# A change to a kernel

A Trainium2 kernel in raw Bass. Each change is traced through the code before it is run; then its result is given, and at the end why.

## The inputs

The reference program's inputs, by name, type and shape:

~~~text
L0_attn_x: float32 [8, 512, 128]
L0_attn_Wq: float32 [128, 128]
L0_attn_bq: float32 [128]
L0_attn_Wk: float32 [128, 128]
L0_attn_bk: float32 [128]
L0_attn_Wv: float32 [128, 128]
L0_attn_bv: float32 [128]
L0_attn_gamma: float32 [128]
L0_attn_beta: float32 [128]
L0_ffn_ln_scale: float32 [128]
L0_ffn_ln_bias: float32 [128]
L0_ffn_attn_w: float32 [128, 128]
L0_ffn_attn_b: float32 [128]
L0_ffn_gate_w: float32 [8, 128]
L0_ffn_w1: float32 [8, 128, 512]
L0_ffn_b1: float32 [8, 512]
L0_ffn_w2: float32 [8, 512, 128]
L0_ffn_b2: float32 [8, 128]
L0_ffn_next_w: float32 [128, 128]
L0_ffn_next_b: float32 [128]
~~~

## The kernel

This version passes the check below. Parts that the changes do not touch are left out, as marked.

~~~python
from contextlib import ExitStack
import concourse.bass as bass
from concourse import mybir
F32 = mybir.dt.float32
BF16 = mybir.dt.bfloat16
I32 = mybir.dt.int32
ALU = mybir.AluOpType
ACT = mybir.ActivationFunctionType
AX = mybir.AxisListType
P = 128
B, T, C = 8, 512, 128
HEADS, DH = 16, 8
E, HID = 8, 512
MB = 2
NT = B * T // P
TB = T // P
STEPS = B // MB
MT = NT // MB
LOADS = ((0, 2 * TB), (2 * TB, 2 * TB), (4 * TB, NT - 4 * TB))
GROUPS = ((0, 4 * TB), (4 * TB, 2 * TB), (6 * TB, 2 * TB))
FIRST = {t0 // TB: k for k, (t0, n) in enumerate(GROUPS)}
EC = T // 2
HC = HID // P
G = 4
NG = HEADS // G
PARTS = 3
VW = DH + 1
SPLIT = PARTS * PARTS * DH
MROW = SPLIT
LIVE = MROW + 1 + PARTS
BLOCK = 3
BAR_ROWS = 48
STACK = LIVE + BAR_ROWS
assert BAR_ROWS * BLOCK >= P and STACK <= P
QROWS = PARTS * DH + 1 + PARTS
BAR_KEYS = (0.0, 2.0 ** -37, 2.0 ** 13, 2.0 ** 63)
BAR_QUERIES = (-2.0 ** 62, -2.0 ** 12, -2.0 ** -38)
# ... lines 38 to 44 stand in the diff
TOP12 = -4096
class Tokens:
    def __init__(self, eng):
        self.eng, self.counts = eng, {}
    def next(self, sem, n=1):
        key = id(sem)
        count = self.counts.get(key, (sem, 0))[1] + n
        self.counts[key] = (sem, count)
        return count
    def settle(self):
        for sem, count in self.counts.values():
            self.eng.sem_inc(sem, -count)
        self.counts = {}
def rsqrt_newton(link, dve, y, t, a, steps):
    link(dve.tensor_scalar(t.bitcast(I32), a.bitcast(I32), 1, None, ALU.logical_shift_right))
    link(dve.tensor_scalar(y.bitcast(I32), t.bitcast(I32), -1, RSQRT_SEED, ALU.mult, ALU.add))
    for _ in range(steps):
        link(dve.tensor_tensor(t, y, y, ALU.mult))
        link(dve.tensor_tensor(t, t, a, ALU.mult))
        link(dve.tensor_scalar(t, t, -0.5, 1.5, ALU.mult, ALU.add))
        link(dve.tensor_tensor(y, y, t, ALU.mult))
def row_sum(link, dve, total, s16, s8, s4, s2, src):
    add = dve.tensor_tensor
    link(dve.tensor_reduce(s16, src.rearrange("p n (k l) -> p n l k", l=16), AX.X, ALU.add))
    v = s16.rearrange("p n (a b l) -> p n a b l", a=2, b=2)
    link(add(s8, v[:, :, :, 0, :], v[:, :, :, 1, :], ALU.add))
    link(add(s4, s8[:, :, 0, :], s8[:, :, 1, :], ALU.add))
    v = s4.rearrange("p n (a b) -> p n a b", b=2)
    link(add(s2, v[:, :, :, 0], v[:, :, :, 1], ALU.add))
    link(add(total, s2[:, :, 0], s2[:, :, 1], ALU.add))
# ... lines 75 to 77 left out
def build_program(nc, ctx, x, wq, wk, wv, wattn, wnext, w1, w2, cols, rows, out):
    def sb(name, shape, dt=F32, where=ctx):
        return where.enter_context(nc.sbuf_tensor(name, shape, dt))
    def sem(name):
        return ctx.enter_context(nc.semaphore(name))
    x_tiles = x.rearrange("b (n p) c -> p (b n) c", p=P)
    out_tiles = out.rearrange("b (n p) c -> p (b n) c", p=P)
    q_dram = nc.dram_tensor("q_scratch", (B, QROWS, HEADS, T), BF16, kind="Internal").ap()
    k_dram = nc.dram_tensor("k_scratch", (B, 2 * PARTS - 1, DH, HEADS, T), BF16, kind="Internal").ap()
    mask_dram = nc.dram_tensor("mask_scratch", (NT, P), BF16, kind="Internal").ap()
    x_all = sb("x_all", [P, NT, C])
    xn_all = sb("xn_all", [P, NT, C])
    gate_all = sb("gate_all", [P, NT, C])
    v_all = sb("v_all", [P, NT, HEADS * VW])
    zero_all = sb("zero_all", [P, NT])
    live_all = sb("live_all", [P, NT])
    ones_b = sb("ones_b", [PARTS, T], BF16)
    ident = sb("ident", [P, P])
    ident_b = sb("ident_b", [P, P], BF16)
    bar_q = sb("bar_q", [BAR_ROWS, T], BF16)
    bar_k = sb("bar_k", [BAR_ROWS, T], BF16)
    q_fixed = sb("q_fixed", [HEADS, 1 + PARTS, T], BF16)
    rows_sb = sb("rows_sb", [P, 4, C])
    half = sb("half", [P, 2, C])
    UNIT_DMAS = 16 * (2 * PARTS + 1)
    w1_room, w2_room = sb("w1_room", [P, E * HID]), sb("w2_room", [P, E * HC * C])
    assert NG * G * T == 2 * E * HID == 2 * E * HC * C
    w1_sb = w1_room[:, :].rearrange("p (e h) -> p e h", e=E)
    w2_sb = w2_room[:, :].rearrange("p (e j d) -> p e j d", e=E, j=HC)
    def stack_of(room):
        return room[:, :].bitcast(BF16).rearrange("p (g h t) -> p g h t", g=NG, h=G)
    q_own, k_own = sb("q_own", [P, E * HID]), sb("k_own", [P, E * HID])
# ... lines 110 to 116 stand in the diff
            n = QROWS if r == PARTS - 1 else PARTS * DH
            src = q_dram[bass.ds(b, 1), 0:n, G * g:G * g + G, :].rearrange("b r h t -> (b r) (h t)")
            sp.dma_start(qx[par][PARTS * DH * r:PARTS * DH * r + n, g].rearrange("p h t -> p (h t)"),
                         src).then_inc(stack_in[par][g], 16)
    def load_keys(sp, b, par, g):
        for r in range(PARTS):
            src = k_dram[bass.ds(b, 1), r:r + PARTS, :, G * g:G * g + G, :].rearrange("b p d h t -> (b p d) (h t)")
            sp.dma_start(kx[par][PARTS * DH * r:PARTS * DH * (r + 1), g].rearrange("p h t -> p (h t)"),
                         src).then_inc(stack_in[par][g], 16)
    def load_mask(sp, b, par, g, done):
# ... lines 127 to 138 stand in the diff
        def s1(name, shape, dt=F32):
            return sb(name, shape, dt, one)
        wq_sb, wk_sb, wv_sb = s1("wq_sb", [P, C]), s1("wk_sb", [P, C]), s1("wv_sb", [P, C])
        wattn_sb, wnext_sb = s1("wattn_sb", [P, C]), s1("wnext_sb", [P, C])
        cols_sb = s1("cols_sb", [P, cols.shape[1]])
        bq, bk, ln_scale, ln_bias, attn_b = (cols_sb[:, k:k + 1] for k in range(5))
        b2 = [cols_sb[:, 5 + e:6 + e] for e in range(E)]
        b1 = [[cols_sb[:, 5 + E + HC * e + j:6 + E + HC * e + j] for j in range(HC)] for e in range(E)]
        ones_p = s1("ones_p", [P, P], BF16)
        bias_rest = s1("bias_rest", [P, 2, C])
        bias_part = s1("bias_part", [P, PARTS, 2, C], BF16)
        bias_rows = s1("bias_rows", [P, 2, C], BF16)
# ... lines 151 to 154 left out
        cen, work = xn_all, gate_all
        quo = s1("quo", [P, TB, C])
        qhi = s1("qhi", [P, TB, C])
        qlo = s1("qlo", [P, TB, C])
        xl_st = s1("xl_st", [P, 2, TB, C])
        shift = s1("shift", [P, NT])
        xnT = s1("xnT", [P, 2, T])
        xlT = s1("xlT", [P, T])
        xaT = s1("xaT", [P, T])
        hid = s1("hid", [P, 2, HC, EC])
        eoT = s1("eoT", [P, T])
        full = s1("full", [P, 2, T])
        rest = s1("rest", [P, 2, T])
        mask_b = s1("mask_b", [P, NT], BF16)
        maskT = s1("maskT", [NT, P], BF16)
        parts = s1("parts", [P, 2, 2, PARTS, T], BF16)
        TRX, TRL, QB, KB, VB, XB, H0B = range(7)
        x_in = [sem(f"x_in{k}") for k in range(len(LOADS))]
# ... lines 173 to 196 left out
        def store_parts(sp, i, o):
            for k in range((PARTS, 2 * PARTS - 1)[o]):
                part = k_dram[i:i + 1, k] if o == 1 else q_dram[i:i + 1, DH * k:DH * k + DH]
                dst = part.rearrange("b d h t -> (b h) d t")
                sp.dma_start(dst, parts[:, i % 2, o, k % PARTS, :]).then_inc(parts_out[i % 2][o], 16)
            if o == 0:
                sp.dma_start(q_dram[i, PARTS * DH:QROWS].rearrange("r h t -> h r t"),
                             q_fixed[:, :, :]).then_inc(parts_out[i % 2][0], 16)
        with nc.Block() as block:
            @block.sync
            def _(sp):
                for k, (t0, n) in enumerate(LOADS):
                    sp.dma_start(x_all[:, t0:t0 + n, :], x_tiles[:, t0:t0 + n, :]).then_inc(x_in[k], 16)
                    if k == 0:
                        sp.dma_start(rows_sb[:, :, :],
                                     rows.unsqueeze(0).broadcast_to([P, 4, C])).then_inc(rows_in, 16)
                    if k == 1:
                        for dst, src in ((wq_sb, wq), (wk_sb, wk), (wattn_sb, wattn), (wv_sb, wv), (wnext_sb, wnext)):
                            sp.dma_start(dst[:, :], src).then_inc(w_in, 16)
                        sp.dma_start(cols_sb[:, :], cols).then_inc(w_in, 16)
                sp.dma_start(w1_sb, w1.rearrange("e d h -> d e h")).then_inc(w_ffn_in, 16)
                sp.dma_start(w2_sb.rearrange("p e j d -> p (e j) d"),
                             w2.rearrange("e (j p) d -> p (e j) d", p=P)).then_inc(w_ffn_in, 16)
                tok = Tokens(sp)
                for i in range(B - 1):
                    sp.wait_ge(low_ready, tok.next(low_ready))
                    for o in range(2):
# ... lines 224 to 230 stand in the diff
            @block.gpsimd
            def _(pool):
                pool.memset(ident[:, :], 0.0).then_inc(blank, 1)
                pool.memset(ident_b[:, :], 0.0).then_inc(blank, 1)
                pool.memset(ones_p[:, :], 1.0).then_inc(blank, 1)
                pool.memset(ones_b[:, :], 1.0).then_inc(blank, 1)
                pool.memset(bias_rows[:, :, :], 0.0).then_inc(blank, 1)
                pool.memset(q_fixed[:, :, :], 0.0).then_inc(blank, 1)
                pool.wait_ge(blank, 6)
# ... lines 240 to 245 left out
                pool.sem_inc(consts, 2)
                chain = [0]
                def link(ins):
                    chain[0] += 1
                    ins.then_inc(pool_self, 1)
                    pool.wait_ge(pool_self, chain[0])
# ... lines 252 to 257 left out
                for p in range(PARTS):
                    on_p = slice(32 * p, 32 * p + 1)
                    link(pool.tensor_copy(bias_rows[on_p, :, :], bias_part[on_p, p]))
                pool.sem_inc(bias_ready, 1)
                def below(bar, k, value, sign=1):
                    link(pool.affine_select(out=bar[:, 0:P], in_=bar[:, 0:P], compare_op=ALU.is_ge, fill=value,
                                            base=-k * sign, pattern=[[sign, P]], channel_multiplier=-BLOCK * sign))
                def bar_rows():
# ... lines 266 to 272 left out
                    for bar in (bar_k, bar_q):
                        ins = pool.tensor_copy(bar[:, P:T].rearrange("p (n t) -> p n t", t=P),
                                               bar[:, 0:P].unsqueeze(1).broadcast_to([BAR_ROWS, TB - 1, P]))
                    link(ins)
                    pool.sem_inc(bars_ready, 1)
                bar_rows()
                tt = pool.tensor_tensor
                def second_roots(group):
                    at = slice(group[0], group[0] + group[1])
                    for _ in range(3):
                        link(tt(t2[:, at], y2[:, at], y2[:, at], ALU.mult))
                        link(tt(t2[:, at], t2[:, at], v2[:, at], ALU.mult))
                        link(pool.tensor_scalar(t2[:, at], t2[:, at], -0.5, 1.5, ALU.mult, ALU.add))
                        link(tt(y2[:, at], y2[:, at], t2[:, at], ALU.mult))
                    if group == GROUPS[0]:
# ... lines 288 to 294 left out
                def first_roots(tok, group):
                    at = slice(group[0], group[0] + group[1])
                    a_, y_, t_, u_, s_, sh_, sl_, rem_ = (v[:, at] for v in (a, y, t, t3, s, sh, sl, rem))
                    pool.wait_ge(seeds_ready, tok.next(seeds_ready))
                    for _ in range(3):
                        link(tt(t_, y_, y_, ALU.mult))
                        link(tt(t_, t_, a_, ALU.mult))
                        link(pool.tensor_scalar(t_, t_, -0.5, 1.5, ALU.mult, ALU.add))
# ... lines 303 to 308 left out
                    link(tt(t_, t_, t_, ALU.add))
# ... lines 310 to 314 left out
                    link(tt(s_, s_, t_, ALU.add))
                def root_halves(group):
                    at = slice(group[0], group[0] + group[1])
                    halves(s[:, at], sh[:, at], sl[:, at], t[:, at], t3[:, at])
                    pool.sem_inc(roots_ready, 1)
                def totals(tok, i):
                    at = slice(TB * i, TB * i + TB)
                    pool.wait_ge(lanes_ready, tok.next(lanes_ready))
                    v = s16[:, at, :].rearrange("p n (a b l) -> p n a b l", a=2, b=2)
                    link(tt(s8[:, at, :, :], v[:, :, :, 0, :], v[:, :, :, 1, :], ALU.add))
                    link(tt(s4[:, at, :], s8[:, at, 0, :], s8[:, at, 1, :], ALU.add))
                    v = s4[:, at, :].rearrange("p n (a b) -> p n a b", b=2)
                    link(tt(s2[:, at, :], v[:, :, :, 0], v[:, :, :, 1], ALU.add))
                    link(tt(rem[:, at], s2[:, at, 0], s2[:, at, 1], ALU.add))
                    link(pool.tensor_scalar(shift[:, at], rem[:, at], -1.0 / C, None, ALU.mult))
                    link(tt(shift[:, at], shift[:, at], y2[:, at], ALU.mult))
                    pool.sem_inc(sums_ready, 1)
                tok = Tokens(pool)
                for i in range(B):
                    if i == 0:
                        pool.wait_ge(seeds_ready, tok.next(seeds_ready))
                    if i in FIRST:
                        second_roots(GROUPS[FIRST[i]])
                    totals(tok, i)
                    if i == 2:
                        root_halves(GROUPS[1])
                    if i == 5:
                        root_halves(GROUPS[2])
                    if i == 1:
                        first_roots(tok, GROUPS[1])
                    if i == 4:
                        first_roots(tok, GROUPS[2])
# ... lines 347 to 349 left out
                for g in range(NG):
                    load_mask(pool, 0, 0, g, mask_in)
                pool.wait_ge(mask_in, 16 * NG)
                for g in range(NG):
                    pool.sem_inc(stack_in[0][g], 16)
                pool.sem_inc(blank, -10)
            @block.vector
            def _(dve):
                chain = [0]
                def link(ins):
                    chain[0] += 1
                    ins.then_inc(dve_self, 1)
                    dve.wait_ge(dve_self, chain[0])
                tt = dve.tensor_tensor
                def means(group):
                    at = slice(group[0], group[0] + group[1])
# ... lines 366 to 376 stand in the diff
                    link(tt(var[:, at], win[:, at, 0], win[:, at, 1], ALU.add))
                    link(tt(var[:, at], var[:, at], win[:, at, 2], ALU.add))
                    link(tt(var[:, at], var[:, at], win[:, at, 3], ALU.add))
                    link(dve.tensor_scalar(a[:, at], var[:, at], 1.0 / C, 1e-5, ALU.mult, ALU.add))
                    link(dve.tensor_scalar(v2[:, at], var[:, at], (1.0 + 1e-5) / C, 1e-5 * 1e-5, ALU.mult, ALU.add))
                def seeds(group):
                    at = slice(group[0], group[0] + group[1])
                    both, bits, first = small[:, 2:4, at], small[:, 6:8, at], small[:, 4:6, at]
                    link(dve.tensor_scalar(bits.bitcast(I32), both.bitcast(I32), 1, None, ALU.logical_shift_right))
                    link(dve.tensor_scalar(first.bitcast(I32), bits.bitcast(I32), -1, RSQRT_SEED, ALU.mult, ALU.add))
                    dve.sem_inc(seeds_ready, 1)
                def roots(group):
                    at = slice(group[0], group[0] + group[1])
                    a_, y_, t_, s_, sh_, sl_, r_, nr_, rem_ = (v[:, at] for v in (a, y, t, s, sh, sl, r, nr, rem))
                    seeds(group)
                    for _ in range(3):
                        link(tt(t_, y_, y_, ALU.mult))
                        link(tt(t_, t_, a_, ALU.mult))
                        link(dve.tensor_scalar(t_, t_, -0.5, 1.5, ALU.mult, ALU.add))
# ... lines 396 to 402 left out
                    link(dve.scalar_tensor_tensor(out=rem_, in0=t_, scalar=-2.0, in1=rem_, op0=ALU.mult, op1=ALU.add))
# ... lines 404 to 406 left out
                    link(dve.scalar_tensor_tensor(out=s_, in0=t_, scalar=0.5, in1=s_, op0=ALU.mult, op1=ALU.add))
# ... lines 408 to 411 left out
                    dve.sem_inc(root_done, 1)
                def inverses(tok, group):
                    at = slice(group[0], group[0] + group[1])
# ... lines 415 to 417 left out
                def quotients(i):
                    tiles = slice(TB * i, TB * i + TB)
                    cu, wu = cen[:, tiles, :], work[:, tiles, :]
                    link(tt(quo[:, :, :], cu, r[:, tiles].unsqueeze(2).broadcast_to([P, TB, C]), ALU.mult))
                    link(dve.tensor_scalar(qhi[:, :, :].bitcast(I32), quo[:, :, :].bitcast(I32), TOP12, None, ALU.bitwise_and))
                    link(tt(qlo[:, :, :], quo[:, :, :], qhi[:, :, :], ALU.subtract))
                    for in0, by, in1, op, dst in (
                            (qhi, sh, cu, ALU.subtract, wu), (qlo, sh, wu, ALU.add, wu),
                            (qhi, sl, wu, ALU.add, wu), (qlo, sl, wu, ALU.add, wu),
                            (wu, nr, quo, ALU.add, xn_all[:, tiles, :])):
# ... lines 428 to 432 left out
                    dve.sem_inc(xn_ready, 1)
                def sums(i):
                    tiles = slice(TB * i, TB * i + TB)
                    dve.tensor_reduce(s16[:, tiles, :], xn_all[:, tiles, :].rearrange("p n (k l) -> p n l k", l=16),
                                      AX.X, ALU.add).then_inc(lanes_ready, 1)
                def masks():
                    dve.wait_ge(sums_ready, B)
                    link(dve.tensor_scalar(zero_all[:, :], rem[:, :], 0.0, None, ALU.is_equal))
                    link(dve.tensor_scalar(live_all[:, :], zero_all[:, :], -1.0, 1.0, ALU.mult, ALU.add))
                    dve.tensor_scalar(mask_b[:, :], zero_all[:, :], -BIG, None, ALU.mult).then_inc(mask_ready, 1)
                def rests(tok, i):
                    dve.wait_ge(split_ready, tok.next(split_ready, 2))
                    tt(rest[:, :, :], full[:, :, :], parts[:, i % 2, :, 0, :], ALU.subtract).then_inc(rest_ready, 1)
                    dve.wait_ge(rest_ready, i + 1)
                def lows(tok, i):
                    dve.wait_ge(mid_ready, tok.next(mid_ready))
                    tt(parts[:, i % 2, :, 2, :], rest[:, :, :], parts[:, i % 2, :, 1, :],
                       ALU.subtract).then_inc(low_ready, 1)
# ... lines 451 to 464 stand in the diff
                    if i in FIRST and i > 0:
                        inverses(tok, GROUPS[FIRST[i]])
                    quotients(i)
# ... lines 468 to 480 stand in the diff
                lows(tok, B - 1)
                link(dve.memset(banks[:, OT, :], 0.0))
                dve.wait_ge(rows_in, 16)
                link(dve.tensor_scalar(half[:, :, :], rows_sb[:, 2:4, :], 0.5, None, ALU.mult))
            @block.scalar
            def _(act):
                act.wait_ge(w_in, 16 * 6)
                act.wait_ge(consts, 1)
                act.sem_inc(vb_free, 1)
                for s in range(2):
                    act.sem_inc(parts_out[s][0], 16 * STORES[0])
                    act.sem_inc(parts_out[s][1], 16 * STORES[1])
# ... lines 493 to 509 left out
                def gelu_out(tok, i):
                    act.wait_ge(next_done, tok.next(next_done))
                    act.activation(gate_all[:, TB * i:TB * i + TB, :].rearrange("p n c -> p (n c)"), banks[:, VB, :],
                                   ACT.Gelu).then_inc(vb_free, 1)
                    if i < B - 1:
# ... lines 515 to 527 left out
                def values_out(tok, i):
                    act.wait_ge(v_done, tok.next(v_done))
                    at = slice(TB * i, TB * i + TB)
# ... lines 531 to 542 left out
                for i in range(B):
                    n, last = i % STEPS, i == B - 1
# ... lines 545 to 548 left out
                    if last:
# ... lines 550 to 561 left out
                    if last:
                        mids(tok, i)
                    if not last:
# ... lines 565 to 570 left out
                    if not last:
# ... lines 572 to 575 left out
            def _(pe):
# ... lines 577 to 605 left out
                def bias_first(row):
                    return mm(banks[:, VB, :], ones_p[:, :],
                              bias_rows[:, row:row + 1, :].broadcast_to([P, TB, C]), start=True, stop=False)
                def hold(n):
                    for _ in range(n):
                        mm(banks[:, TRX, :], ones_p[:, :], bias_rows[:, 0:1, :].broadcast_to([P, TB, C]),
# ... lines 612 to 628 left out
                for i in range(B):
# ... lines 630 to 632 left out
                    if i == B - 1:
# ... lines 634 to 655 left out
                    if i < B - 1:
                        hold(LATE_ROWS.get(i + 1, 0))
# ... lines 658 to 660 left out
                    if i < B - 1:
                        attn_product(tok, i + 1)
                hold(IDLE_PRODUCTS)
    with ExitStack() as two:
        def s2b(name, shape, dt=F32):
            return sb(name, shape, dt, two)
        SCHUNKS = ([(3, (h,)) for h in range(G)] + [(2, (h,)) for h in range(G)]
                   + [(1, (0, 1)), (1, (2, 3)), (0, tuple(range(G)))])
        KCHUNKS = ([((0, (h,)),) for h in range(G)] + [((2, (0, 1)),), ((2, (2, 3)),)]
                   + [((1, (h,)), (3, (h,))) for h in range(G)])
# ... lines 671 to 673 left out
        for c, parts_of in enumerate(KCHUNKS):
            at = c * T
            for k, heads in parts_of:
                for h in heads:
                    KPLACE[k, h] = at
                    at += T - P * k
            assert at == (c + 1) * T
        UNITS = B * NG
# ... lines 682 to 687 left out
        vg = s2b("vg", [P, NG, TB, G, VP])
        pt = s2b("pt", [P, NK * T])
        mx = s2b("mx", [P, 2, G, TB])
        mneg = s2b("mneg", [P, 2, G * TB])
        mparts = s2b("mparts", [P, 2, P], BF16)
        mT = s2b("mT", [PARTS * G * TB, 2, P], BF16)
        ots = s2b("ots", [P, T])
        rec = s2b("rec", [P, TB, G, 2])
        att = s2b("att", [P, TB, C])
        res = s2b("res", [P, TB, C])
        seed = s2b("seed", [P, 2, TB])
        newton = s2b("newton", [P, TB])
# ... lines 700 to 705 stand in the diff
        mrow_in = [sem("mrow_in0"), sem("mrow_in1")]
        s_done, s_free = sem("s_done"), sem("s_free")
        mparts_ready, mt_done, mT_ready = (sem(n) for n in ("mparts_ready", "mt_done", "mT_ready"))
        st_done, exp_done = sem("st_done"), sem("exp_done")
        early_free, late_free = sem("early_free"), sem("late_free")
        ot_done, ots_ready, otr_done = sem("ot_done"), sem("ots_ready"), sem("otr_done")
        dve_self, act_self, pool_self = sem("dve_self2"), sem("act_self2"), sem("pool_self2")
        stats_ready, res_free, out_ready, out_stored = (sem(n) for n in (
            "stats_ready", "res_free", "out_ready", "out_stored"))
        tanh_ready, gate_free = sem("tanh_ready"), sem("gate_free")
        factors_ready, half_out = sem("factors_ready"), sem("half_out")
        with nc.Block() as block:
            @block.sync
            def _(sp):
                def maxima(tok, par, g):
                    sp.wait_ge(mT_ready, tok.next(mT_ready))
                    sp.dma_start(qx[par][MROW + 1:LIVE, g].rearrange("p h (n t) -> p (h n) t", t=P),
# ... lines 723 to 727 left out
                def batch(tok, b):
                    par, last = b % 2, b == B - 1
                    if b == B - 3:
                        for s in range(2):
                            for o in range(2):
                                sp.wait_ge(parts_out[s][o], 16 * STORES[o] * (B // 2 + 1))
                    for g in range(NG):
                        if g < NG - 1:
                            maxima(tok, par, g + 1)
# ... lines 737 to 743 stand in the diff
                        store(tok, b - 1)
                        for k in range(0, TB, 2):
                            sp.wait_ge(half_out, k // 2 + 1)
                            sp.dma_start(out_tiles[:, b * TB + k:b * TB + k + 2, :],
                                         mixed[:, k:k + 2, :]).then_inc(out_stored, 16)
                        sp.wait_ge(out_stored, 16 * (B - 1) + 32)
                def store(tok, b):
                    sp.wait_ge(out_ready, tok.next(out_ready))
# ... lines 752 to 761 stand in the diff
            @block.gpsimd
            def _(pool):
                tt = pool.tensor_tensor
                chain = [0]
                def link(ins):
                    chain[0] += 1
                    ins.then_inc(pool_self, 1)
                    pool.wait_ge(pool_self, chain[0])
                def maxima(u):
                    pool.wait_ge(s_free, released(u))
                    part = [mparts[:, u % 2, G * TB * p:G * TB * (p + 1)] for p in range(PARTS)]
# ... lines 773 to 777 left out
                def values_in(b, g):
                    pool.tensor_copy(vg[:, g, :, :, VW * (g % 2):VW * (g % 2 + 1)],
                                     v_all[:, b * TB:b * TB + TB, G * VW * g:G * VW * (g + 1)].rearrange(
                                         "p n (h w) -> p n h w", w=VW))
                def normalise(tok):
                    var, y = seed[:, 0], seed[:, 1]
                    pool.wait_ge(stats_ready, tok.next(stats_ready))
                    for _ in range(3):
                        link(tt(newton[:, :], y, y, ALU.mult))
                        link(tt(newton[:, :], newton[:, :], var, ALU.mult))
                        link(pool.tensor_scalar(newton[:, :], newton[:, :], -0.5, 1.5, ALU.mult, ALU.add))
                        link(tt(y, y, newton[:, :], ALU.mult))
                    link(tt(mix[:, 0], res[:, :, :], aggr[:, :, 0:1].broadcast_to([P, TB, C]), ALU.subtract))
# ... lines 791 to 800 stand in the diff
                def mix_out(b):
                    at = bass.ds(b * TB, TB)
                    link(tt(mix[:, 0], mix[:, 1], gate[:, :, :], ALU.mult))
                    pool.sem_inc(gate_free, 1)
                    if b > 0:
                        pool.wait_ge(out_stored, 16 * b)
# ... lines 807 to 816 stand in the diff
                    for g in range(NG):
                        if not (last and g >= NG - 2):
                            maxima(NG * b + g + 2)
                        if g == 0 and not first:
                            values_in(b, NG - 1)
                        if g > 0 and not last:
                            values_in(b + 1, g - 1)
                        if g == 0 and not first:
                            gate_in(tok, b - 1)
                        if g == 1 and not first:
# ... lines 827 to 837 stand in the diff
                link(pool.memset(mparts[:, :, :], 0.0))
                tok = Tokens(pool)
                for u in range(2):
                    maxima(u)
                for b in range(B):
                    batch(tok, b)
            @block.vector
            def _(dve):
                chain = [0]
                def link(ins):
                    chain[0] += 1
                    ins.then_inc(dve_self, 1)
                    dve.wait_ge(dve_self, chain[0])
# ... lines 851 to 860 left out
                def attended(tok, pair):
                    dve.wait_ge(otr_done, tok.next(otr_done))
                    v = banks[:, S0 + slots[0] % SLOTS, :].rearrange("p (n j w) -> p n j w", n=TB, j=G)[
                        :, :, :, 0:VP].rearrange("p n j (u w) -> p n j u w", u=2)
                    link(dve.reciprocal(rec[:, :, :, :], v[:, :, :, :, DH]))
                    for u in range(2):
                        at = G * DH * (2 * pair + u)
                        ins = tt(att[:, :, at:at + G * DH].rearrange("p n (j d) -> p n j d", d=DH), v[:, :, :, u, 0:DH],
                                 rec[:, :, :, u].unsqueeze(3).broadcast_to([P, TB, G, DH]), ALU.mult)
                    ins.then_inc(s_free, 1)
                    slots[0] += 1
# ... lines 872 to 886 stand in the diff
                        dve.wait_ge(s_free, SLOTS + slots[0])
                        for k in range(TB):
                            at = b * TB + k
                            ins = dve.scalar_tensor_tensor(out=res[:, k, :], in0=att[:, k, :],
                                                           scalar=live_all[:, at:at + 1], in1=xn_all[:, at, :],
                                                           op0=ALU.mult, op1=ALU.add)
                        link(ins)
                    if piece == 1:
                        for k in range(TB):
                            ins = dve.bn_stats(stats[:, k, :], res[:, k, :])
# ... lines 897 to 901 left out
                    if piece == 3:
                        link(dve.tensor_scalar(seed[:, 0], aggr[:, :, 1], 1e-8, None, ALU.add))
                        rsqrt_newton(link, dve, seed[:, 1], bits[:, :], seed[:, 0], 0)
                        dve.sem_inc(stats_ready, 1)
                def batch(tok, b):
                    first, last = b == 0, b == B - 1
                    for g in range(NG):
                        for c in range(NS):
                            if not (last and g >= NG - 2):
# ... lines 911 to 913 left out
                            if c == 6 and g == 0 and not first:
                                attended(tok, 1)
                            if not first:
# ... lines 917 to 919 left out
                    if last:
# ... lines 921 to 925 left out
                dve.sem_inc(s_free, SLOTS)
                dve.sem_inc(res_free, 1)
# ... lines 928 to 931 left out
                for b in range(B):
                    batch(tok, b)
            @block.scalar
            def _(act):
                places = [0]
                def bank():
                    places[0] += 1
                    return ST0 + (places[0] - 1) % RING
                def maxima(tok, u):
                    act.wait_ge(mt_done, tok.next(mt_done))
                    act.activation(mT[:, u % 2, :], banks[:, bank(), :].bitcast(BF16)[0:PARTS * G * TB, 0:P],
                                   ACT.Copy).then_inc(exp_done, 1)
# ... lines 944 to 951 stand in the diff
                    act.activation(ots[:, :], banks[:, OT, :], ACT.Copy).then_inc(ots_ready, 1)
                def batch(tok, b):
                    first, last = b == 0, b == B - 1
                    for g in range(NG):
                        for j in range(NK):
                            if j == 0 and not (first and g == 0):
                                act.wait_ge(early_free, tok.next(early_free))
                            if j == EARLY[1] and g % 2 == 1:
                                act.wait_ge(late_free, tok.next(late_free))
                            act.wait_ge(st_done, tok.next(st_done))
                            act.activation(pt[:, T * j:T * j + T], banks[:, bank(), :],
                                           ACT.Exp, scale=SCALE).then_inc(exp_done, 1)
                            if j == 3 and g % 2 == 0 and not (first and g == 0):
                                output(tok)
                            if j == 3 and not (last and g == NG - 1):
# ... lines 967 to 973 stand in the diff
                act.sem_inc(exp_done, RING)
                act.sem_inc(gate_free, 1)
                tok = Tokens(act)
                maxima(tok, 0)
                for b in range(B):
                    batch(tok, b)
            @block.tensor
            def _(pe):
# ... lines 982 to 991 left out
                def chunk(tok, par, u, c):
                    q, heads = SCHUNKS[c]
                    g, w = u % NG, P * (q + 1)
                    by = par if u < NG else 1 - par
                    bank = slot(tok)
                    for i, h in enumerate(heads):
                        o = banks[:, bank, w * i:w * i + w]
                        if q > 0:
                            mm(o[:, 0:w - P], qx[by][0:LIVE, g, h, P * q:P * q + P], kx[by][0:LIVE, g, h, 0:w - P],
                               start=True, stop=True)
                        ins = mm(o[:, w - P:w], qx[by][0:STACK, g, h, P * q:P * q + P],
                                 kx[by][0:STACK, g, h, w - P:w], start=True, stop=True)
# ... lines 1004 to 1008 left out
                def keys(tok, par, g, j):
                    bank, at = place(tok), 0
                    for k, heads in KCHUNKS[j]:
                        n = T - P * k
                        for h in heads:
                            o = banks[:, bank, at:at + n]
                            if k < TB - 1:
                                mm(o[:, P:n], kx[par][0:LIVE, g, h, P * k:P * k + P],
                                   qx[par][0:LIVE, g, h, P * k + P:T], start=True, stop=True)
                            ins = mm(o[:, 0:P], kx[par][0:STACK, g, h, P * k:P * k + P],
                                     qx[par][0:STACK, g, h, P * k:P * k + P], start=True, stop=True)
                            at += n
                    ins.then_inc(st_done, 1)
                def values(u, part):
                    g = u % NG
                    blocks, behind = part
                    pe.wait_ge(exp_done, shown(u, behind - 1))
                    for k in blocks:
                        n = T - P * k
                        for h in range(G):
                            ins = mm(banks[32 * h:32 * h + VP, OT, P * k:T], vg[:, g, k, h, :],
# ... lines 1030 to 1033 left out
                    bank = slot(tok)
                    pe.wait_ge(ots_ready, tok.next(ots_ready))
                    for k in range(TB):
                        ins = pe.transpose(banks[:, bank, P * k:P * k + P], ots[:, P * k:P * k + P], ident[:, :])
                    ins.then_inc(otr_done, 1)
                def batch(tok, b):
                    par, first, last = b % 2, b == 0, b == B - 1
                    for g in range(NG):
                        u = NG * b + g
# ... lines 1043 to 1050 stand in the diff
                        keys(tok, par, g, 0)
                        keys(tok, par, g, 1)
                        if ahead:
                            chunk(tok, par, g + 2, 1)
                        keys(tok, par, g, 2)
                        if ahead:
                            chunk(tok, par, g + 2, 2)
                        keys(tok, par, g, 3)
                        if ahead:
# ... lines 1060 to 1077 left out
                            chunk(tok, par, g + 2, 8)
                        keys(tok, par, g, 7)
                        if ahead:
                            chunk(tok, par, g + 2, 9)
                        keys(tok, par, g, 8)
                        values(u, EARLY)
                        keys(tok, par, g, 9)
                        if ahead:
                            chunk(tok, par, g + 2, 10)
# ... lines 1087 to 1095 stand in the diff
                        mm(banks[:, ST0 + RING - 1, :], qx[0][0:LIVE, u, 0, 0:P], kx[0][0:LIVE, u, 0, :],
                           start=True, stop=True)
                        if (u, c) == (1, 5):
                            maxima(tok, 0)
                for b in range(B):
                    batch(tok, b)
_COLS = ["L0_attn_bq", "L0_attn_bk", "L0_ffn_ln_scale", "L0_ffn_ln_bias", "L0_ffn_attn_b"]
_ROWS = ["L0_attn_bv", "L0_ffn_next_b", "L0_attn_gamma", "L0_attn_beta"]
def kernel(**inputs):
# ... lines 1105 to 1109 left out
    arrays = {
        "x": a["L0_attn_x"],
        "wq": a["L0_attn_Wq"], "wk": a["L0_attn_Wk"], "wv": a["L0_attn_Wv"],
        "wattn": a["L0_ffn_attn_w"].T, "wnext": a["L0_ffn_next_w"].T,
        "w1": a["L0_ffn_w1"], "w2": a["L0_ffn_w2"],
        "cols": np.concatenate([np.stack([a[k] for k in _COLS]), a["L0_ffn_b2"], b1]).T,
        "rows": np.stack([a[k] for k in _ROWS]),
# ... lines 1117 to 1123 left out
    args.append(nc.dram_tensor("out_0_dram", (B, T, C), F32, kind="ExternalOutput").ap())
# ... lines 1125 to 1127 left out
~~~

## The check

Each version is built for the chip and then run in the instruction-level simulator with its race detector on. The run must end, and the outputs must be finite and agree with the reference within bounds. A version can fail by a data race, a semaphore race, a deadlock, NaN or inf, wrong values, a read of memory that it has not written, or a refusal by the build. The simulator fills memory that was never written with NaN and refuses most reads of bytes that still belong to an earlier tile.

## Change 1, to the kernel above

~~~diff
--- before.py
+++ after.py
@@ -38,7 +38,7 @@
 STORES = (PARTS + 1, 2 * PARTS - 1)
 BIG = 2.0 ** 100
 HELD = 22
-LATE_ROWS = {2: 6, 5: 8}
+LATE_ROWS = {2: 6}
 IDLE_PRODUCTS = 8
 SCALE = float(DH) ** -0.5
 RSQRT_SEED = 0x5F3759DF
@@ -110,7 +110,7 @@
     qx, kx = [stack_of(q_own), stack_of(w1_room)], [stack_of(k_own), stack_of(w2_room)]
     stack_in = [[sem(f"stack_in{par}_{g}") for g in range(NG)] for par in range(2)]
     mask_in = sem("first_mask_in")
-    fixed_in = [sem("fixed_in_even"), sem("fixed_in_odd")]
+    fixed_in = [[sem(f"fixed_in{par}_{g}") for g in range(NG)] for par in range(2)]
     banks = ctx.enter_context(nc.psum_tensor("banks", [P, 8, 512], F32))
     def load_queries(sp, b, par, g):
         for r in range(PARTS):
@@ -127,12 +127,12 @@
         src = mask_dram[bass.ds(b * TB, TB), :].rearrange("n t -> (n t)")
         sp.dma_start(kx[par][MROW:MROW + 1, g],
                      src.unsqueeze(0).unsqueeze(0).broadcast_to([1, G, T])).then_inc(done, 16)
-    def load_fixed(sp, par):
-        sp.dma_start(kx[par][MROW + 1:LIVE].rearrange("p g h t -> p (g h) t"),
-                     ones_b[:, :].unsqueeze(1).broadcast_to([PARTS, HEADS, T])).then_inc(fixed_in[par], 16)
+    def load_fixed(sp, par, g):
+        sp.dma_start(kx[par][MROW + 1:LIVE, g],
+                     ones_b[:, :].unsqueeze(1).broadcast_to([PARTS, G, T])).then_inc(fixed_in[par][g], 16)
         for stack, bar in ((kx[par], bar_k), (qx[par], bar_q)):
-            sp.dma_start(stack[LIVE:STACK].rearrange("p g h t -> p (g h) t"),
-                         bar[:, :].unsqueeze(1).broadcast_to([BAR_ROWS, HEADS, T])).then_inc(fixed_in[par], 16)
+            sp.dma_start(stack[LIVE:STACK, g],
+                         bar[:, :].unsqueeze(1).broadcast_to([BAR_ROWS, G, T])).then_inc(fixed_in[par][g], 16)
     SLOTS, RING = 4, 3
     S0, ST0, OT = 0, SLOTS, SLOTS + RING
     with ExitStack() as one:
@@ -224,7 +224,8 @@
                         store_parts(sp, i, o)
                     if i == 1:
                         sp.wait_ge(bars_ready, 1)
-                        load_fixed(sp, 0)
+                        for g in range(NG):
+                            load_fixed(sp, 0, g)
                     if 2 <= i < 2 + NG:
                         load_queries(sp, 0, 0, i - 2)
                         load_keys(sp, 0, 0, i - 2)
@@ -366,11 +367,13 @@
                     xg = x_all[:, at, :]
                     row_sum(link, dve, mean[:, at], s16[:, at, :], s8[:, at, :, :], s4[:, at, :], s2[:, at, :], xg)
                     link(dve.tensor_scalar(mean[:, at], mean[:, at], 1.0 / C, None, ALU.mult))
-                def variances(group):
+                def centred(group):
                     t0, n = group
                     at = slice(t0, t0 + n)
                     xg = x_all[:, at, :]
                     link(tt(cen[:, at, :], xg, mean[:, at].unsqueeze(2).broadcast_to([P, n, C]), ALU.subtract))
+                def variances(group):
+                    at = slice(group[0], group[0] + group[1])
                     link(tt(work[:, at, :], cen[:, at, :], cen[:, at, :], ALU.mult))
                     link(dve.tensor_reduce(win[:, at, :], work[:, at, :].rearrange("p n (w k) -> p n w k", k=32),
                                            AX.X, ALU.add))
@@ -451,14 +454,17 @@
                     dve.wait_ge(low_ready, i + 1)
                 def statistics(group):
                     means(group)
+                    centred(group)
                     variances(group)
                     seeds(group)
                 tok = Tokens(dve)
                 dve.wait_ge(x_in[0], 16)
                 means(LOADS[0])
+                centred(LOADS[0])
                 variances(LOADS[0])
                 dve.wait_ge(x_in[1], 16)
                 means(LOADS[1])
+                centred(LOADS[1])
                 variances(LOADS[1])
                 roots(GROUPS[0])
                 for i in range(B):
@@ -468,13 +474,17 @@
                     sums(i)
                     if i > 1:
                         lows(tok, i - 2)
+                    if i == 3:
+                        means(GROUPS[2])
+                        centred(GROUPS[2])
+                    if i == 4:
+                        variances(GROUPS[2])
+                        seeds(GROUPS[2])
                     if i > 0:
                         rests(tok, i - 1)
                     if i == 1:
                         dve.wait_ge(x_in[2], 16)
                         statistics(GROUPS[1])
-                    if i == 4:
-                        statistics(GROUPS[2])
                 masks()
                 lows(tok, B - 2)
                 rests(tok, B - 1)
@@ -700,6 +710,8 @@
         mix = s2b("mix", [P, 2, TB, C])
         mixed = s2b("mixed", [P, TB, C])
         gate = s2b("gate", [P, TB, C])
+        last_gate = s2b("last_gate", [P, TB, C])
+        factors = s2b("factors", [P, 2, TB, C])
         stats = s2b("stats2", [P, TB, 6])
         aggr = s2b("aggr2", [P, TB, 2])
         bits = s2b("bits", [P, TB])
@@ -737,7 +749,11 @@
                         elif not last:
                             maxima(tok, 1 - par, 0)
                         if not last:
+                            if b == 0:
+                                load_fixed(sp, 1, g)
                             load(b + 1, 1 - par, g)
+                            if (b, g) == (0, 1):
+                                store_parts(sp, B - 1, 1)
                         if g == 0 and b >= 2:
                             store(tok, b - 2)
                     if last:
@@ -752,10 +768,8 @@
                     sp.dma_start(out_tiles[:, bass.ds(b * TB, TB), :], mixed[:, :, :]).then_inc(out_stored, 16)
                 tok = Tokens(sp)
                 sp.wait_ge(low_ready, B)
-                for o in range(2):
-                    store_parts(sp, B - 1, o)
                 sp.wait_ge(w2_done, B)
-                load_fixed(sp, 1)
+                store_parts(sp, B - 1, 0)
                 maxima(tok, 0, 0)
                 for b in range(B):
                     batch(tok, b)
@@ -791,10 +805,10 @@
                     link(tt(mix[:, 1], mix[:, 0], y.unsqueeze(2).broadcast_to([P, TB, C]), ALU.mult))
                     pool.sem_inc(res_free, 1)
                 def gate_in(tok, b):
-                    gel = gate_all[:, b * TB:b * TB + TB, :]
+                    gel, into = gate_all[:, b * TB:b * TB + TB, :], last_gate if b == B - 1 else gate
                     pool.wait_ge(tanh_ready, tok.next(tanh_ready))
-                    link(tt(gate[:, :, :], gate[:, :, :], gel, ALU.mult))
-                    link(tt(gate[:, :, :], gate[:, :, :], gel, ALU.add))
+                    link(tt(into[:, :, :], into[:, :, :], gel, ALU.mult))
+                    link(tt(into[:, :, :], into[:, :, :], gel, ALU.add))
                 def scaled():
                     link(tt(mix[:, 0], mix[:, 1], half[:, 0:1, :].broadcast_to([P, TB, C]), ALU.mult))
                     link(tt(mix[:, 1], mix[:, 0], half[:, 1:2, :].broadcast_to([P, TB, C]), ALU.add))
@@ -807,10 +821,9 @@
                     tt(mixed[:, :, :], mix[:, 0], x_all[:, at, :], ALU.add).then_inc(out_ready, 1)
                 def last_factors(tok, b):
                     at = bass.ds(b * TB, TB)
-                    link(tt(mix[:, 1], gate[:, :, :], half[:, 1:2, :].broadcast_to([P, TB, C]), ALU.mult))
-                    link(tt(mix[:, 1], mix[:, 1], x_all[:, at, :], ALU.add))
-                    link(tt(mix[:, 0], gate[:, :, :], half[:, 0:1, :].broadcast_to([P, TB, C]), ALU.mult))
-                    pool.wait_ge(out_stored, 16 * b)
+                    link(tt(factors[:, 1], last_gate[:, :, :], half[:, 1:2, :].broadcast_to([P, TB, C]), ALU.mult))
+                    link(tt(factors[:, 1], factors[:, 1], x_all[:, at, :], ALU.add))
+                    link(tt(factors[:, 0], last_gate[:, :, :], half[:, 0:1, :].broadcast_to([P, TB, C]), ALU.mult))
                     pool.sem_inc(factors_ready, 1)
                 def batch(tok, b):
                     first, last = b == 0, b == B - 1
@@ -827,11 +840,14 @@
                             normalise(tok)
                         if g == 2 and not first:
                             scaled()
+                        if last and g == 2:
+                            gate_in(tok, b)
+                            last_factors(tok, b)
                         if g == 3 and not first:
                             mix_out(b - 1)
                     if last:
-                        gate_in(tok, b)
-                        last_factors(tok, b)
+                        pool.wait_ge(out_stored, 16 * b)
+                        pool.sem_inc(factors_ready, 1)
                 link(pool.memset(vg[:, :, :, :, :], 0.0))
                 for g in range(NG):
                     values_in(0, g)
@@ -872,15 +888,15 @@
                 def last_rows():
                     link(dve.tensor_scalar(seed[:, 0], aggr[:, :, 1], 1e-8, None, ALU.add))
                     rsqrt_newton(link, dve, seed[:, 1], bits[:, :], seed[:, 0], 3)
-                    dve.wait_ge(factors_ready, 1)
+                    dve.wait_ge(factors_ready, 2)
                     for k in range(0, TB, 2):
                         two = slice(k, k + 2)
                         for i in (k, k + 1):
                             ins = dve.tensor_scalar(res[:, i, :], res[:, i, :], aggr[:, i, 0:1], seed[:, 1, i:i + 1],
                                                     ALU.subtract, ALU.mult)
                         link(ins)
-                        link(tt(res[:, two, :], res[:, two, :], mix[:, 0, two, :], ALU.mult))
-                        tt(mixed[:, two, :], res[:, two, :], mix[:, 1, two, :], ALU.add).then_inc(half_out, 1)
+                        link(tt(res[:, two, :], res[:, two, :], factors[:, 0, two, :], ALU.mult))
+                        tt(mixed[:, two, :], res[:, two, :], factors[:, 1, two, :], ALU.add).then_inc(half_out, 1)
                 def batch_stats(tok, b, piece):
                     if piece == 0:
                         dve.wait_ge(res_free, tok.next(res_free))
@@ -944,8 +960,9 @@
                     act.wait_ge(exp_done, RING + places[0])
                     act.sem_inc(mT_ready, 1)
                 def tanh_of(tok, b):
-                    act.wait_ge(gate_free, tok.next(gate_free))
-                    act.activation(gate[:, :, :], gate_all[:, b * TB:b * TB + TB, :], ACT.Tanh,
+                    if b < B - 1:
+                        act.wait_ge(gate_free, tok.next(gate_free))
+                    act.activation((last_gate if b == B - 1 else gate)[:, :, :], gate_all[:, b * TB:b * TB + TB, :], ACT.Tanh,
                                    scale=0.5).then_inc(tanh_ready, 1)
                 def output(tok):
                     act.wait_ge(ot_done, tok.next(ot_done))
@@ -967,7 +984,7 @@
                                 maxima(tok, g + 1)
                             if (g, j) == (0, 7) and not first:
                                 tanh_of(tok, b - 1)
-                            if (g, j) == (3, 9) and last:
+                            if (g, j) == (1, 7) and last:
                                 tanh_of(tok, b)
                     if last:
                         output(tok)
@@ -1043,8 +1060,8 @@
                         ahead = u + 2 < UNITS
                         pe.wait_ge(mrow_in[g % 2], tok.next(mrow_in[g % 2], 16))
                         if ahead:
-                            if first and g == 2:
-                                pe.wait_ge(fixed_in[1], 48)
+                            if u + 2 < 2 * NG:
+                                pe.wait_ge(fixed_in[(u + 2) // NG][(u + 2) % NG], 48)
                             loaded = stack_in[par if g + 2 < NG else 1 - par][(g + 2) % NG]
                             pe.wait_ge(loaded, tok.next(loaded, UNIT_DMAS))
                             chunk(tok, par, g + 2, 0)
@@ -1087,9 +1104,9 @@
                     if last:
                         values(UNITS - 1, LATE)
                         outputs(tok)
-                pe.wait_ge(fixed_in[0], 48)
                 tok = Tokens(pe)
                 for u in range(2):
+                    pe.wait_ge(fixed_in[0][u], 48)
                     pe.wait_ge(stack_in[0][u], tok.next(stack_in[0][u], UNIT_DMAS))
                     for c in range(NS):
                         chunk(tok, 0, u, c)
~~~

### Trace

1. Hunks in order.
- `LATE_ROWS` loses key 5, so one `hold` count in block 1 changes (bank TRX).
- `fixed_in` goes from 2 semaphores to 8, indexed [par][g].
- `load_fixed` takes a group g and writes only that group's slice.
- Block 1 sync loops g over `load_fixed(sp, 0, g)`.
- `variances` is split into `centred` and `variances`. Group 2's statistics move: means and centring to i == 3, variances and seeds to i == 4, before `rests`.
- New tiles `last_gate` and `factors`.
- Block 2 sync: `load_fixed(sp, 1, g)` goes inside batch 0, `store_parts(B-1, 1)` to (0,1), and `store_parts(B-1, 0)` behind the w2_done wait.
- Pool: `gate_in` and `last_factors` of the last batch use the new tiles at g == 2. The out_stored wait moves to the end with a second `factors_ready` increment.
- Vector waits for 2 and reads `factors`. Scalar's last tanh moves to (1,7) without gate_free.
- PE waits on `fixed_in` per unit.

2. `hold(LATE_ROWS.get(i + 1, 0))`: key 5 now yields 0, as keys 1, 3 and 4 already do. The loop body is matmuls on bank TRX with no printed increment. The default path is legal, so this is pacing only.

3. `load_fixed` shapes. `kx[par][MROW+1:LIVE, g]` is rows 73 to 75, [3, 4, 512]. The source `ones_b` broadcasts to [3, G, T]. `stack[LIVE:STACK, g]` is rows 76 to 123, [48, 4, 512], and its source is [48, G, T]. Three DMAs of 16 give 48 per (par, g), which equals the PE's wait value. Do the rows meet other loads? Keys write 0 to 71, the mask row 72, queries 0 to 75 of qx; fixed writes 73 to 123 of kx and 76 to 123 of qx. They are disjoint.

4. PE coverage. The preamble waits `fixed_in[0][0]` and `[0][1]` before units 0 and 1. Batch 0: g=0 waits for unit 2, [0][2]; g=1 for unit 3, [0][3]; g=2 for unit 4, [1][0]; g=3 for unit 5, [1][1]. Batch 1: g=0 waits [1][2], g=1 waits [1][3]; at g=2, u+2 = 8 and the test fails. So each of the eight slices is awaited before its first `chunk`. `keys` of a unit runs two units later on the same queue and reads the same slice. The preamble's extra matmul reads group u of parity 0, already awaited. No uncovered read.

5. Does sync issue parity-1 fixed loads in time, without a cycle? At batch 0, g=0 it passes `maxima(tok, 0, 1)`, then issues `load_fixed(sp, 1, 0)` next to `load(1, 1, 0)`. PE at u=2 needs both that slice and `stack_in[1][0]`. The stack load already stood behind the same `maxima`, so the new wait adds no dependence that was absent. The destinations qx[1] and kx[1] are w1_room and w2_room. `sp.wait_ge(w2_done, B)` still precedes every batch, so the expert weights are no longer read. That closes the overwrite.

6. The moved stores. `store_parts(sp, B-1, 1)` reads `parts[:, 1, 1]`, a tile of stack `one`, now later in block 2 while `two`'s tiles are live. Does a grown `two` reach those bytes, if `two` reuses `one`'s space from the same base?
Printed tiles of `one` before `parts`: five weights 2560, cols 45*4 = 180, ones_p 256, bias_rest 1024, bias_part 1536, bias_rows 512, together 6068. Then quo, qhi, qlo 6144, xl_st 4096, shift 128, xnT 4096, xlT and xaT 4096, hid 8192, eoT 2048, full and rest 8192, masks 320: 43380.
`two`: vg 4*4*4*18*4 = 4608 (VP holds two widths of 9), pt 10*2048 = 20480, mx and mneg 256, mparts and mT 1024, ots 2048, rec 128, att and res 4096, seed and newton 48, mix 4096, mixed 2048, gate 2048, last_gate 2048, factors 4096, stats2 and the rest 144: 47168. That passes 43380.

7. Step 6 leaves out tiles used but not printed, apparently in the omitted lines 151 to 154: s16 (32*16*4 = 2048), s8 1024, s4 512, s2 256, win 512, which is 4352, giving 47732. The `small` tile has at least eight rows of 128 B, 1024, giving 48756, and s, sh, sl, r, nr, rem and t3 add about 1 KiB more. So `parts` begins near 49.8 KB, above 47168. Those lines being left out, placement is probable rather than shown. Even with some overlap, the highest addresses of `two` are stats2, aggr2, bits and factors: factors is written in batch 7, and the statistics need batch 0's attended rows, later than (0,1) on the sync queue's issue though not ordered by a printed wait. The margin holds on this count. Total space: `ctx` about 144.4 KB plus `one` about 62 KB is unchanged, and `two` is smaller.

8. Who reads the moved stores? k_dram[7] and q_dram[7] are loaded in batch 6. At b == 5 sync waits `parts_out[s][o]` for 16*STORES[o]*5: the initial credit plus four stores per parity. Both moved stores are issued before then (start, and (0,1)), so the count is met and no cycle arises. Contents are ready, since `sp.wait_ge(low_ready, B)` comes first. Batch 1 to 5 loads touch other DRAM rows.

9. Statistics of group 2, tiles 24 to 31. `x_in[2]` was awaited at i == 1, covering tiles 16 to 31. At i=3 `means` writes s16, s8, s4, s2 tiles 24 to 31, while `sums(3)` and pool's `totals(3)` use 12 to 15. `centred` writes xn_all tiles 24 to 31, whose quotients come at i=6 and i=7. At i=4 `variances` writes gate_all 24 to 31; Gelu writes tiles of batch 6 and 7 only later. Every op is linked, so the same-engine read-after-write the Trainium skill warns of on VectorE is guarded. `variances` has its own `at`, and no dropped local remains in its printed lines.
Seeds count: group 0 gives 1, group 1 at i=1 gives 2, group 2 at i=4 gives 3; pool asks for 1, 2, 3 at i = 0, 1, 4. `seeds` now precedes `rests(3)`, which lets pool proceed sooner. No wait on another engine is inside the moved work.

10. Last gate. Scalar at batch 7: (0,7) does tanh 6 with its gate_free wait, (1,7) does tanh 7 into `last_gate` with none. That tile has no earlier user in block 2, so the dropped wait protects nothing. gate_free: 7 waits against 1 + mix_out(0..6) = 8; a surplus of one blocks nobody. tanh_ready reaches 8, one Scalar queue, strict FIFO per the Trainium skill; pool awaits 7 at g=0 and 8 at g=2.

11. Cycle check at pool's g == 2 of batch 7. Scalar reaches (1,7) once chunks 0 to 7 of unit 29's keys are done. Its maxima was issued by pool at batch 6 g=3 (24+3+2 = 29), and `values_in(7, 1)` at batch 6 g=2. Units 30 and 31 had their maxima at batch 7 g=0 and g=1, and `values_in(7, 3)` at g=0. Everything PE needs from pool precedes the wait. `normalise` at g=1 has also released res_free. No cycle.

12. `last_factors` writes `factors` from `last_gate`, half and x_all, each link completed, while `mix` still holds batch 6's work for `mix_out(6)` at g=3. Separate tiles remove any clash. First increment gives factors_ready 1. mix_out(6) waits out_stored 96: store(5) was issued at batch 7 g=0. Then pool waits 112, met by sync's `store(tok, 6)` in its last part, and increments to 2. Vector's wait for 2 therefore covers both `factors` and the reuse of `mixed`. The half stores come only after half_out, so they cannot fill 112 early. A wait of 1 would have been too weak, but it was changed.

13. Weighing: no certain fault appears. The riskiest new access is the late read of `parts` after its stack closed. It closes by the byte count of step 7, with hidden lines as the remaining doubt. The early tanh is closed by the separate `last_gate`, and the factor handoff by `dve.wait_ge(factors_ready, 2)`. The forecast is a pass.

Verdict before the run: it passes the check (chance of passing: 86 in 100).

### Result

The version passed the check.

## Why change 1 passed

A near version failed with a semaphore race:

~~~text
SemaphoreRace: PE (I-5039) waits for semaphore $110 fixed_in_odd >= 48, which can be met by SP (I-1879) (incremented it to 16), SP (I-1880) (incremented it to 32), SP (I-1881) (incremented it to 48) and also by SP (I-1891) (incremented it to 64), SP (I-1892) (incremented it to 80), SP (I-1893) (incremented it to 96): on hardware the wait may pass after either.
~~~

From that version to this one:

~~~diff
--- before.py
+++ after.py
@@ -111,5 +111,5 @@
     stack_in = [[sem(f"stack_in{par}_{g}") for g in range(NG)] for par in range(2)]
     mask_in = sem("first_mask_in")
-    fixed_in = [sem("fixed_in_even"), sem("fixed_in_odd")]
+    fixed_in = [[sem(f"fixed_in{par}_{g}") for g in range(NG)] for par in range(2)]
     banks = ctx.enter_context(nc.psum_tensor("banks", [P, 8, 512], F32))
     def load_queries(sp, b, par, g):
@@ -130,8 +130,8 @@
     def load_fixed(sp, par, g):
         sp.dma_start(kx[par][MROW + 1:LIVE, g],
-                     ones_b[:, :].unsqueeze(1).broadcast_to([PARTS, G, T])).then_inc(fixed_in[par], 16)
+                     ones_b[:, :].unsqueeze(1).broadcast_to([PARTS, G, T])).then_inc(fixed_in[par][g], 16)
         for stack, bar in ((kx[par], bar_k), (qx[par], bar_q)):
             sp.dma_start(stack[LIVE:STACK, g],
-                         bar[:, :].unsqueeze(1).broadcast_to([BAR_ROWS, G, T])).then_inc(fixed_in[par], 16)
+                         bar[:, :].unsqueeze(1).broadcast_to([BAR_ROWS, G, T])).then_inc(fixed_in[par][g], 16)
     SLOTS, RING = 4, 3
     S0, ST0, OT = 0, SLOTS, SLOTS + RING
@@ -1061,6 +1061,6 @@
                         pe.wait_ge(mrow_in[g % 2], tok.next(mrow_in[g % 2], 16))
                         if ahead:
-                            if first and g + 2 >= NG:
-                                pe.wait_ge(fixed_in[1], 48 * (g + 3 - NG))
+                            if u + 2 < 2 * NG:
+                                pe.wait_ge(fixed_in[(u + 2) // NG][(u + 2) % NG], 48)
                             loaded = stack_in[par if g + 2 < NG else 1 - par][(g + 2) % NG]
                             pe.wait_ge(loaded, tok.next(loaded, UNIT_DMAS))
@@ -1105,7 +1105,7 @@
                         values(UNITS - 1, LATE)
                         outputs(tok)
-                pe.wait_ge(fixed_in[0], 48 * NG)
                 tok = Tokens(pe)
                 for u in range(2):
+                    pe.wait_ge(fixed_in[0][u], 48)
                     pe.wait_ge(stack_in[0][u], tok.next(stack_in[0][u], UNIT_DMAS))
                     for c in range(NS):
~~~

The place most easily broken is the split of the parity-1 fixed rows into per-group DMAs that are still in flight when the tensor engine starts using them. In the near version all groups of one parity incremented `fixed_in[par]`, while batch 0 waited `pe.wait_ge(fixed_in[1], 48 * (g + 3 - NG))`. At g = 2 that is 48. The message names exactly this: `fixed_in_odd >= 48` can be met by SP I-1879 to I-1881, or also by I-1891 to I-1893, the increments that carry the count from 48 to 96. These are likely the next group's three DMAs.

The rule comes from the message, and the Trainium skill agrees: DMAs complete independently per engine, so with two in flight on one semaphore, a wait that counts only the earlier one can be filled by the later one when the later one's increments are ordered neither after the wait nor after the counted increments, and one semaphore per in-flight slot avoids this.

This version gives each (par, g) its own semaphore. `.then_inc(fixed_in[par][g], 16)` stands on three DMAs, so 48 is the full count and only those three can supply it. `fixed_in[(u + 2) // NG][(u + 2) % NG]` covers units 2 to 7, and `fixed_in[0][u]` units 0 and 1. In the kernel before the change each `fixed_in` received three DMAs in all, and its wait for 48 was likewise the full total.

On a chip. No chip run of this version is shown, and a pass in the simulator leaves that open.

The trace in hindsight. Steps 3 and 4 decided it: three DMAs of 16 make 48 per (par, g), and all eight slices are awaited. They closed coverage without stating why a shared count would race.

Step 12 is right in "`mix_out(6)` waits out_stored 96": the call is `mix_out(b - 1)` with b = 7, so 96 is right for 16*6, and that quote stands; its words "while `mix` still holds batch 6's work" also stand.

Step 6's sum for `one` is "43380": the items listed are 6068 + 6144 + 4096 + 128 + 4096 + 4096 + 8192 + 2048 + 8192 + 320 = 43380, so the figure holds.

Steps 6 and 7 rested on left-out tiles and assumed stack reuse; the pass settles the late `parts` read for the simulator only.

To carry over. When one DMA group awaited at its total is split into pieces awaited one at a time while others are in flight, check that each piece has its own semaphore and a wait for that piece's full count, or that every increment a wait does not count is ordered after that wait or after the increments it counts.
